# Cleanup in the three-block attention and FFN kernel: an unused completion semaphore in the first block, and the placement settings for work on the shared PSUM bank in the attention block

A Trainium2 kernel in raw Bass, reviewed for correctness before it was run.

## The reference

~~~python
import numpy as np
import jax
import jax.numpy as jnp
def _softmax(x, axis=-1):
    return jax.nn.softmax(x, axis=axis)
def _gelu(x):
    return jax.nn.gelu(x, approximate=True)
def _silu(x):
    return jax.nn.silu(x)
def _sigmoid(x):
    return jax.nn.sigmoid(x)
def _layernorm(x, axis=-1, eps=1e-05):
    m = jnp.mean(x, axis=axis, keepdims=True)
    v = jnp.var(x, axis=axis, keepdims=True)
    return (x - m) / jnp.sqrt(v + eps)
def _scatter_add(tgt, idx, src, axis=0):
    return tgt.at[idx].add(src)
def _segment_sum(src, seg, n):
    return jax.ops.segment_sum(src, seg, n)
kernel_name = 'mk_seq_preln_d1_jaxref_r4_537309'
def setup_inputs(seed: int=0):
    np.random.seed(seed)
    _w = jnp.asarray
    def _L0_attn_setup():
        import jax, jax.numpy as jnp
        import numpy as np
        B, T, E, H = (2, 512, 256, 16)
        D = E // H
        key = jax.random.key(seed)
        k = jax.random.split(key, 6)
        return {'x': jax.random.normal(k[0], (B, T, E), dtype=jnp.float32), 'w_att_val': jax.random.normal(k[1], (H, D, D), dtype=jnp.float32) * (6.0 / D) ** 0.5, 'wv_w': jax.random.normal(k[2], (E, E), dtype=jnp.float32) * E ** (-0.5), 'wv_b': jnp.zeros((E,), dtype=jnp.float32), 'out_w': jax.random.normal(k[3], (E, E), dtype=jnp.float32) * E ** (-0.5), 'out_b': jnp.zeros((E,), dtype=jnp.float32)}
    _L0_attn_in = _L0_attn_setup()
    def _L0_ffn_setup():
        import jax, jax.numpy as jnp
        import numpy as np
        BLOCK = 16
        _GRID = jnp.array([0.0, 0.5, 1.0, 1.5, 2.0, 3.0, 4.0, 6.0], dtype=jnp.float32)
        _MID = jnp.array([0.25, 0.75, 1.25, 1.75, 2.5, 3.5, 5.0], dtype=jnp.float32)
        def fp4_quant_dequant(x):
            shape = x.shape
            xb = x.reshape(shape[:-1] + (shape[-1] // BLOCK, BLOCK))
            scale = jnp.max(jnp.abs(xb), axis=-1, keepdims=True) / 6.0
            scale = jnp.maximum(scale, jnp.float32(1e-12))
            xn = xb / scale
            idx = jnp.searchsorted(_MID, jnp.abs(xn))
            q = _GRID[idx] * jnp.sign(xn) * scale
            return q.reshape(shape)
        def fp4_linear(x, w):
            xq = fp4_quant_dequant(x)
            wq = fp4_quant_dequant(w)
            return jnp.einsum('bsk,nk->bsn', xq, wq)
        key = jax.random.key(seed)
        k1, k2, k3, k4 = jax.random.split(key, 4)
        H, I = (256, 704)
        x = jax.random.normal(k1, (4, 1024, H), dtype=jnp.float32)
        w_gate = jax.random.normal(k2, (I, H), dtype=jnp.float32) * 0.02
        w_up = jax.random.normal(k3, (I, H), dtype=jnp.float32) * 0.02
        w_down = jax.random.normal(k4, (H, I), dtype=jnp.float32) * 0.02
        return {'x': x, 'w_gate': w_gate, 'w_up': w_up, 'w_down': w_down}
    _L0_ffn_in = _L0_ffn_setup()
    _d = {'L0_attn_x': _L0_attn_in['x'], 'L0_attn_w_att_val': _L0_attn_in['w_att_val'], 'L0_attn_wv_w': _L0_attn_in['wv_w'], 'L0_attn_wv_b': _L0_attn_in['wv_b'], 'L0_attn_out_w': _L0_attn_in['out_w'], 'L0_attn_out_b': _L0_attn_in['out_b'], 'L0_ffn_w_gate': _L0_ffn_in['w_gate'], 'L0_ffn_w_up': _L0_ffn_in['w_up'], 'L0_ffn_w_down': _L0_ffn_in['w_down']}
    _x0 = _d['L0_attn_x']
    _d['L0_attn_x'] = jax.random.normal(jax.random.fold_in(jax.random.key(seed), 1), (16, 512, 256), dtype=_x0.dtype)
    del _x0
    return _d
def reference(L0_attn_x, L0_attn_w_att_val, L0_attn_wv_w, L0_attn_wv_b, L0_attn_out_w, L0_attn_out_b, L0_ffn_w_gate, L0_ffn_w_up, L0_ffn_w_down):
    def _L0_attn_ref(x, w_att_val, wv_w, wv_b, out_w, out_b):
        import jax, jax.numpy as jnp
        import numpy as np
        B, T, E, H = (2, 512, 256, 16)
        D = E // H
        b, t, e = x.shape
        h, d, _ = w_att_val.shape
        x_h = x.reshape(b, t, h, d).transpose(0, 2, 1, 3)
        xw = jnp.einsum('bhtd,hde->bhte', x_h, w_att_val)
        att = jnp.einsum('bhte,bhse->bhts', xw, x_h) / jnp.sqrt(jnp.asarray(d, x.dtype))
        att = jax.nn.softmax(att, axis=-1)
        vx = x @ wv_w.T + wv_b
        vx = vx.reshape(b, t, h, d).transpose(0, 2, 1, 3)
        o = jnp.einsum('bhts,bhsd->bhtd', att, vx)
        o = o.transpose(0, 2, 1, 3).reshape(b, t, e)
        return o @ out_w.T + out_b
    def _L0_ffn_ref(x, w_gate, w_up, w_down):
        import jax, jax.numpy as jnp
        import numpy as np
        BLOCK = 16
        _GRID = jnp.array([0.0, 0.5, 1.0, 1.5, 2.0, 3.0, 4.0, 6.0], dtype=jnp.float32)
        _MID = jnp.array([0.25, 0.75, 1.25, 1.75, 2.5, 3.5, 5.0], dtype=jnp.float32)
        def fp4_quant_dequant(x):
            shape = x.shape
            xb = x.reshape(shape[:-1] + (shape[-1] // BLOCK, BLOCK))
            scale = jnp.max(jnp.abs(xb), axis=-1, keepdims=True) / 6.0
            scale = jnp.maximum(scale, jnp.float32(1e-12))
            xn = xb / scale
            idx = jnp.searchsorted(_MID, jnp.abs(xn))
            q = _GRID[idx] * jnp.sign(xn) * scale
            return q.reshape(shape)
        def fp4_linear(x, w):
            xq = fp4_quant_dequant(x)
            wq = fp4_quant_dequant(w)
            return jnp.einsum('bsk,nk->bsn', xq, wq)
        gate = fp4_linear(x, w_gate)
        y = fp4_linear(x, w_up)
        h = jax.nn.silu(gate) * y
        return fp4_linear(h, w_down)
    x = L0_attn_x
    x = x + _L0_attn_ref(_layernorm(x, axis=-1), L0_attn_w_att_val, L0_attn_wv_w, L0_attn_wv_b, L0_attn_out_w, L0_attn_out_b)
    x = x + _L0_ffn_ref(_layernorm(x, axis=-1), L0_ffn_w_gate, L0_ffn_w_up, L0_ffn_w_down)
    return x
_drawn_inputs = setup_inputs
def setup_inputs(seed=0):
    import zlib
    import numpy as np
    out = dict(_drawn_inputs(seed))
    spreads = {'L0_attn_wv_b': (0.0, 0.1), 'L0_attn_out_b': (0.0, 0.1)}
    factors = {}
    for name, (base, spread) in spreads.items():
        noise = np.random.default_rng([zlib.crc32(name.encode()), seed]).standard_normal(out[name].shape)
        drawn = base * np.exp(spread * noise) if base else spread * noise
        out[name] = jnp.asarray(drawn.astype(out[name].dtype))
    for name, factor in factors.items():
        out[name] = (out[name] * factor).astype(out[name].dtype)
    return out
~~~

## The kernel before

This version passed the check below.

Parts that the change does not touch are left out, as marked.

~~~python
import concourse.bass as bass
from concourse import mybir
from contextlib import ExitStack
F32 = mybir.dt.float32
F32R = mybir.dt.float32r
ALU = mybir.AluOpType
ACT = mybir.ActivationFunctionType
AX = mybir.AxisListType
P = 128
B, T, E = 16, 512, 256
H, D = 16, 16
I = 704
TT = T // P
TILES = B * TT
HALVES = E // P
HH = H // HALVES
QUAD = 4
QUADS = H // QUAD
BLK = 16
VW = 32
KM = 96
KS = KM + 2
FK = [(k * P, min(P, I - k * P)) for k in range((I + P - 1) // P)]
CH = I // 2
SHIFT_MIN = 2.0 ** 22 + 2
TIE_DOWN = 1.0 - 2.0 ** -22
SCALE_MIN = 1e-12
EPS = 1e-5
# ... lines 29 to 36 left out
def wait(eng, semaphore, count):
    if not (isinstance(count, int) and count <= 0):
        eng.wait_ge(semaphore, count)
def rounds(eng, body, first, loop, last, unroll=2):
    for n in range(first, unroll * loop[0]):
        body(n, n % 2)
# ... lines 43 to 47 left out
def build(nc, x, w_att, wv_w, wv_b, out_w, out_b, w_gate, w_up, w_down, out):
    def dram(name, shape, dt):
        return nc.dram_tensor(name, shape, dt, kind="Internal").ap()
# ... lines 51 to 56 left out
    with whole:
        def sb(name, shape, dt=F32, ctx=whole):
            return ctx.enter_context(nc.sbuf_tensor(name, shape, dt))
# ... lines 60 to 71 left out
        sems = {n: whole.enter_context(nc.semaphore(n)) for n in
# ... lines 73 to 97 left out
def first_block(nc, ctx, x, w_att, wv_w, wv_b, out_w, out_b, w_gate, w_up, w_down,
                xn, splits, v_dense, stats, mean_var, rstd, minus_half, eps, ident, x_all, out_T, out_bias,
                x_split, q_split, gate_up_kept, down_kept, sems, qw_high, qw_low, vw_high, vw_low, v_bias):
    def sb(name, shape, dt=F32):
        return ctx.enter_context(nc.sbuf_tensor(name, shape, dt))
    def pb(name, shape):
        return ctx.enter_context(nc.psum_tensor(name, shape, F32))
    def sem(name):
        return ctx.enter_context(nc.semaphore(name))
    NGU = 2 * I // P
    SPLIT, REST = I // P, I % P
    FULL = I // P
# ... lines 110 to 119 left out
    vw = sb("vw", [P, HALVES, E])
    ow = sb("ow", [P, HALVES, E])
    vw_dh = sb("vw_dh", [P, HALVES, E])
    vw_T = sb("vw_T", [P, HALVES, E])
    qw = sb("qw", [P, HALVES, P])
    turn_bank = [pb(f"turn_bank{k}", [P, 4, P]) for k in range(2)]
    x_bank = [pb(f"x_half{a}", [P, T]) for a in range(HALVES)]
    q_bank = [pb(f"q_half{a}", [P, T]) for a in range(HALVES)]
    v_bank = [pb(f"v_tiles{a}", [P, 2, E]) for a in range(2)]
    xh, xl, qh, ql = (splits[:, k] for k in range(4))
    bn_done, mv_done, rstd_base, rstd_done, xn_done, xh_done, qh_done = (
        sems[n] for n in ("bn_done", "mv_done", "rstd_base", "rstd_done", "xn_done", "xh_done",
                          "qh_done"))
    x_stored, q_stored = ([sems[f"{n}_stored{a}"] for a in range(HALVES)] for n in "xq")
    x_first, gu_loaded, dn_loaded, vw_loaded, ow_loaded, qw_loaded, bias_loaded, kept = (
        sem(n) for n in ("x_first", "gu_loaded", "dn_loaded", "vw_loaded", "ow_loaded", "qw_loaded",
                         "bias_loaded", "kept"))
    ident_zero, ident_made, qw_zero, consts = sem("ident_zero"), sem("ident_made"), sem("qw_zero"), sem("consts")
    vw_ordered, turned, moved = sem("vw_ordered"), sem("turned"), sem("moved")
    qw_high_done, qw_split, vw_high_done, vw_split = (
        sem(n) for n in ("qw_high_done", "qw_split", "vw_high_done", "vw_split"))
    x_turned, xl_done, q_made, ql_done, v_made, v_done = (
        sem(n) for n in ("x0_turned", "x0_low_done", "q0_made", "q0_low_done", "v0_made", "v0_done"))
    dn_quantized = sem("dn_quantized")
    amax_done, scale_done, inverse_done, units_done, mag_done, shifted, unshifted, quantized = (
        sem(n) for n in ("amax_done", "scale_done", "inverse_done", "units_done", "mag_done", "shifted",
                         "unshifted", "quantized"))
    def chunk(tiles, at, width, first):
        flat = [t[:, :, :].rearrange("p r e -> p (r e)")[:, at:at + width] for t in tiles]
        k = slice((first + at) // BLK, (first + at + width) // BLK)
        return (*flat, scale[:, k], inverse[:, k])
    GU_CHUNKS = [(r, min(4, NGU - r)) for r in range(0, NGU, 4)]
    CHUNKS = [chunk((gu, gu_units, gu_mag), r * E, n * E, 0) for r, n in GU_CHUNKS]
    CHUNKS.append(chunk((dn, dn_units, dn_mag), 0, HALVES * I, NGU * E))
    TURNS = [([vw_dh[:, n, a * P:(a + 1) * P] for a in range(HALVES) for n in range(HALVES)],
              vw_T[:, :, :], (vw_ordered, HALVES)),
             ([ow[:, n, a * P:(a + 1) * P] for a in range(HALVES) for n in range(HALVES)],
              out_T[:, :, :], (ow_loaded, 16))]
    GATE_UP_FROM = len(TURNS)
    for c, (r, n) in enumerate(GU_CHUNKS):
        for a in range(HALVES):
            TURNS.append(([gu[:, k, a * P:(a + 1) * P] for k in range(r, r + n)],
                          gate_up_T[:, a, r * P:(r + n) * P], (quantized, c + 1)))
    for n in range(HALVES):
        TURNS.append(([dn[:, n, at:at + w] for at, w in FK[0:4]], down_T[:, 0:4, n * P:(n + 1) * P],
                      (dn_quantized, 1)))
    for k, (at, w) in enumerate(FK[4:]):
        TURNS.append(([dn[:, n, at:at + w] for n in range(HALVES)], down_T[0:w, 4 + k, :],
                      (dn_quantized, 1)))
    with nc.Block() as block:
        @block.sync
        def _(sp):
            def load_x(at, n, loaded):
                sp.dma_start(x_all[:, at * TT:(at + n) * TT, :],
                             x[at:at + n].rearrange("b (s p) e -> p (b s) e", p=P)).then_inc(loaded, 16)
            def store(a, dst, high, low, stored):
                for k, t in enumerate((high, low)):
                    sp.dma_start(dst[0:1, a, k].rearrange("o d h t -> (o d h) t"), t[:, a, :].bitcast(F32))\
                      .then_inc(stored[a], 16)
# ... lines 179 to 184 left out
            sp.dma_start(gu[:, SPLIT + 1:NGU, :], w_up[P - REST:I, :].rearrange("(r p) e -> p r e", p=P))\
              .then_inc(gu_loaded, 16)
            sp.dma_start(v_bias[:, :], wv_b.partition_broadcast(P)).then_inc(bias_loaded, 16)
            sp.dma_start(dn[:, :, :], w_down.rearrange("(n p) k -> p n k", p=P)).then_inc(dn_loaded, 16)
            sp.dma_start(ow[:, :, :], out_w.rearrange("(n p) e -> p n e", p=P)).then_inc(ow_loaded, 16)
            sp.dma_start(out_bias[:, :], out_b.partition_broadcast(P)).then_inc(bias_loaded, 16)
            for a in range(HALVES):
                sp.wait_ge(xl_done, a + 1)
                store(a, x_split, xh, xl, x_stored)
            for a in range(HALVES):
                sp.wait_ge(ql_done, a + 1)
                store(a, q_split, qh, ql, q_stored)
            for c, (r, n) in enumerate(GU_CHUNKS):
# ... lines 198 to 209 left out
        def _(pool):
# ... lines 211 to 222 left out
            for d in range(2):
                pool.wait_ge(mv_done, TT * (d + 1))
                wait(pool, xn_done, TT * d)
                pool.tensor_tensor(rstd[:, :], mean_var[:, :, 1], eps[:, :], ALU.add).then_inc(rstd_base, 1)
                pool.wait_ge(rstd_base, d + 1)
                pool.tensor_tensor(rstd[:, :], rstd[:, :], minus_half[:, :], ALU.pow).then_inc(rstd_done, 1)
# ... lines 229 to 232 left out
        def _(act):
# ... lines 234 to 251 left out
            for a in range(HALVES):
                act.wait_ge(x_turned, a + 1)
                act.activation(xh[:, a, :], x_bank[a][:, :], ACT.Copy).then_inc(xh_done, 1)
            magnitude(0)
            for a in range(HALVES):
                act.wait_ge(q_made, a + 1)
                act.activation(qh[:, a, :], q_bank[a][:, :], ACT.Copy, scale=D ** -0.5).then_inc(qh_done, 1)
            magnitude(1)
# ... lines 260 to 267 left out
        def _(pe):
            def turn(n):
                src, dst, before = TURNS[n]
                pe.wait_ge(*before)
# ... lines 272 to 278 left out
            for a in range(HALVES):
                pe.wait_ge(xn_done, TT)
                for s in range(TT):
                    m = pe.transpose(x_bank[a][:, s * P:(s + 1) * P], xn[:, s, a * P:(a + 1) * P], ident[:, :])
                m.then_inc(x_turned, 1)
            pe.wait_ge(qw_split, HALVES)
            for a in range(HALVES):
                pe.wait_ge(xl_done, a + 1)
                terms = [(qw_low, xl), (qw_low, xh), (qw_high, xl), (qw_high, xh)]
                for k, (w, xs) in enumerate(terms):
                    m = pe.matmul(q_bank[a][:, :], w[:, a, :], xs[:, a, :], start=(k == 0),
                                  stop=(k == len(terms) - 1))
                m.then_inc(q_made, 1)
            turn(1)
            pe.wait_ge(vw_split, 1)
            for s in range(TT):
# ... lines 295 to 299 left out
                if s % 2 == 1:
                    m.then_inc(v_made, 1)
            for n in range(2, len(TURNS)):
                turn(n)
        @block.vector
        def _(dve):
# ... lines 306 to 314 left out
            def normalize(d):
                dve.wait_ge(rstd_done, d + 1)
                if d > 0:
                    dve.wait_ge(x_turned, HALVES)
                for s in range(TT):
                    normalized(dve, xn[:, s, :], x_all[:, d * TT + s:d * TT + s + 1, :], mean_var[:, s, 0:1],
# ... lines 321 to 341 left out
            def low_x(a):
                dve.wait_ge(xh_done, a + 1)
                dve.tensor_tensor(xl[:, a, :], x_bank[a][:, :], xh[:, a, :].bitcast(F32), ALU.subtract)\
                   .then_inc(xl_done, 1)
            def low_q(a):
                dve.wait_ge(qh_done, a + 1)
                dve.scalar_tensor_tensor(out=ql[:, a, :], in0=q_bank[a][:, :], scalar=D ** -0.5,
                                         in1=qh[:, a, :].bitcast(F32), op0=ALU.mult, op1=ALU.subtract)\
                   .then_inc(ql_done, 1)
            dve.wait_ge(x_first, 16)
            statistics(0)
# ... lines 353 to 372 left out
            dve.tensor_tensor(vw_low[:, :, :], vw_T[:, :, :], vw_high[:, :, :].bitcast(F32),
                              ALU.subtract).then_inc(vw_split, 1)
            low_x(1)
            scale_of(0)
            amax(1)
            invert(0)
            scale_of(1)
            in_units(0)
            invert(1)
            low_q(0)
            low_q(1)
            in_units(1)
            normalize(1)
            dve.wait_ge(dn_loaded, 16)
            amax(2)
            shift(0, mag_done, shifted)
            scale_of(2)
            dve.wait_ge(bias_loaded, 16)
            for a in range(2):
                dve.wait_ge(v_made, a + 1)
                dve.tensor_tensor(v_dense[:, 2 * a:2 * a + 2, :], v_bank[a][:, :, :],
                                  v_bias[:, :].unsqueeze(1).broadcast_to([P, 2, E]), ALU.add).then_inc(v_done, 1)
            invert(2)
            shift(0, shifted, unshifted)
            shift(1, mag_done, shifted)
            amax(3)
            in_units(2)
            scale_of(3)
            shift(1, shifted, unshifted)
            invert(3)
            shift(2, mag_done, shifted)
            in_units(3)
            shift(2, shifted, unshifted)
            shift(3, mag_done, shifted)
            shift(3, shifted, unshifted)
            dve.wait_ge(unshifted, len(CHUNKS))
            src, units, _, sc, _ = CHUNKS[-1]
            dve.tensor_tensor(blocks(src), blocks(units), spread(sc, BLK), ALU.mult).then_inc(dn_quantized, 1)
def attention_block(nc, ctx, x, max_rows, xn, splits, v_dense, stats, mean_var, rstd, minus_half, eps, ident,
                    x_all, out_T, out_bias, x_split, q_split, gate_up_kept, down_kept, sems,
                    qw_high, qw_low, vw_high, vw_low, v_bias):
    def sb(name, shape, dt=F32):
        return ctx.enter_context(nc.sbuf_tensor(name, shape, dt))
    def pb(name, shape):
        return ctx.enter_context(nc.psum_tensor(name, shape, F32))
    def sem(name):
        return ctx.enter_context(nc.semaphore(name))
# ... lines 420 to 434 left out
    misc = pb("misc", [P, T])
    stack_loaded = [sem(f"stack_loaded{g}") for g in range(QUADS)]
    max_loaded = [sem(f"max_loaded{g}") for g in range(QUADS)]
    bn_done, mv_done, rstd_base, rstd_done, xn_done, xh_done, qh_done = (
        sems[n] for n in ("bn_done", "mv_done", "rstd_base", "rstd_done", "xn_done", "xh_done",
                          "qh_done"))
    x_stored, q_stored = ([sems[f"{n}_stored{a}"] for a in range(HALVES)] for n in "xq")
    x_loaded, ffn_loaded = sem("x_loaded"), sem("ffn_loaded")
    STACK = 6 * 16
    zeros_set, pool_set, v_spread = sem("zeros_set"), sem("pool_set"), sem("v_spread")
    bias_added, max_stored = sem("bias_added"), sem("max_stored")
    m_ready, m_used, m_split, m_low, m_turned = (
        sem(n) for n in ("m_ready", "m_used", "m_split", "m_low", "m_turned"))
    s_ready, p_ready, pv_done, pv_saved = (
        sem(n) for n in ("s_ready", "p_ready", "pv_done", "pv_saved"))
    misc_ready, misc_used, recip_done = sem("misc_ready"), sem("misc_used"), sem("recip_done")
    LAST = B * QUADS - 1
    PRODUCTS = QUADS * QUAD * TT
    BANK = [0, 1, 2] * 13 + [1] + [0, 1, 2] * 8
    assert len(BANK) == PRODUCTS
    def bank_of(g, k):
        at = QUAD * TT * g + k
        return BANK[at], next(d for d in range(1, PRODUCTS) if BANK[(at - d) % PRODUCTS] == BANK[at])
    IN_STEP = {(0, 0): "x0", (0, 1): "q0", (0, 2): "rows3", (0, 3): "turn0",
               (1, 0): "turn1", (1, 1): "proj0", (1, 2): "rows0", (1, 3): "proj1",
               (2, 0): "x1", (2, 1): "q1", (2, 2): "rows1", (2, 3): "v0",
               (3, 0): "v1", (3, 2): "rows2"}
    ALL = list(IN_STEP.values())
    PREPARE = ("x0", "q0", "x1", "q1", "v0", "v1")
    FINISH = ("rows3", "turn0", "turn1", "proj0", "proj1")
    def stands(kind, b):
        if kind is None:
            return False
        if not isinstance(b, int):
            return True
        return {0: kind not in FINISH, B - 1: kind not in PREPARE,
                B: kind in FINISH}.get(b, True)
    def use(kind, b):
        order = [k for k in ALL if stands(k, b)]
        if isinstance(b, int):
            before = sum(stands(k, n) for n in range(b) for k in ALL)
        else:
            before = len(ALL) * b - len(FINISH)
        return before + order.index(kind)
    def prepared(c):
        return not isinstance(c, int) or c < B
    MISC_PE = (3, 3)
    MISC_DVE = ((0, 3), (0, 3))
    MISC_ACT = 3
    STATS = [(0, 3), (1, 0), (1, 1), (1, 2)]
    AGGREGATE = (1, 3)
    NORMALIZE = [(2, 2), (2, 3), (3, 1), (3, 3)]
    POOL_SETS = [("zeros", 1), ("ones", 0), ("ones", 1), ("values", 0), ("zeros", 2), ("zeros", 3),
                 ("ones", 2), ("ones", 3)]
    SET_COUNT = {"zeros": 2, "ones": 1, "values": 2 * QUADS}
    def pool_sets(kind, g):
        return sum(SET_COUNT[k] for k, _ in POOL_SETS[:POOL_SETS.index((kind, g)) + 1])
    with nc.Block() as block:
        @block.gpsimd
        def _(pool):
            def fill(n, at, value):
                wait(pool, pool_set, n)
                pool.memset(at, value).then_inc(pool_set, 1)
                return n + 1
            def set_up(sets, n):
                for kind, g in sets:
                    if kind == "zeros":
                        n = fill(n, q_stack[g][64:96, :, :].bitcast(F32), 0.0)
                        n = fill(n, x_stack[g][64:96, :, :].bitcast(F32), 0.0)
                    elif kind == "ones":
# ... lines 505 to 511 left out
            def deviation(d):
                pool.wait_ge(mv_done, TT * (d + 1))
                wait(pool, xn_done, TT * d)
                pool.tensor_tensor(rstd[:, :], mean_var[:, :, 1], eps[:, :], ALU.add).then_inc(rstd_base, 1)
                pool.wait_ge(rstd_base, d + 1)
                pool.tensor_tensor(rstd[:, :], rstd[:, :], minus_half[:, :], ALU.pow).then_inc(rstd_done, 1)
            def quad(b, g, first):
                i = QUADS * b + g
                if not first:
                    pool.wait_ge(misc_used, use("v1", b - 1) + 1)
                pool.wait_ge(xn_done, TT * (b + 1))
                if not first:
                    pool.wait_ge(pv_done, TT * (i - QUADS) + TT)
                at = x_all[:, bass.ds(i, 1), :].rearrange("p o e -> p (o e)")
                pool.tensor_tensor(at, at, out_bias[:, :], ALU.add).then_inc(bias_added, 1)
                pool.tensor_copy(v[g][:, :, :, 0:D], v_dense[:, :, g * QUAD * D:(g + 1) * QUAD * D]
                                 .rearrange("p s (h d) -> p s h d", d=D)).then_inc(v_spread, 1)
# ... lines 529 to 598 left out
        def _(pe):
# ... lines 600 to 614 left out
            def weigh_values(i, b, g, j, start):
# ... lines 616 to 623 left out
                m.then_inc(pv_done, 1)
            def prepare(half, kind, c):
                a = int(kind[1])
                if kind[0] == "x":
                    if half == 0:
                        pe.wait_ge(xn_done, TT * (c + 1))
                    for s in range(2 * half, 2 * half + 2):
                        m = pe.transpose(misc[:, s * P:(s + 1) * P], xn[:, s, a * P:(a + 1) * P], ident[:, :])
                elif kind[0] == "q":
                    terms = [(qw_low, xl), (qw_low, xh), (qw_high, xl), (qw_high, xh)]
                    for k in range(2 * half, 2 * half + 2):
                        w, xs = terms[k]
                        m = pe.matmul(misc[:, :], w[:, a, :], xs[:, a, :], start=(k == 0),
                                      stop=(k == len(terms) - 1))
                else:
                    s = 2 * a + half
                    terms = [(xs, w, n) for xs, w in ((xl, vw_low), (xl, vw_high), (xh, vw_low), (xh, vw_high))
                             for n in range(HALVES)]
                    for k, (xs, w, n) in enumerate(terms):
                        m = pe.matmul(misc[:, half * E:(half + 1) * E], xs[:, n, s * P:(s + 1) * P], w[:, n, :],
                                      start=(k == 0), stop=(k == len(terms) - 1))
                if half == 1:
                    m.then_inc(misc_ready, 1)
            def other(half, kind, b):
                k = use(kind, b)
                if half == 0 and not (isinstance(k, int) and k == 0):
                    pe.wait_ge(misc_used, k)
                if kind in PREPARE:
                    prepare(half, kind, b + 1)
                    return
                if kind[:4] == "rows":
                    g = int(kind[4])
                    if half == 0:
                        pe.wait_ge(pv_saved, QUADS * (b - (g == 3)) + g + 1)
                    for s in range(2 * half, 2 * half + 2):
                        m = pe.transpose(misc[:, s * P:(s + 1) * P], pv_rows[g % 2][:, s * P:(s + 1) * P],
                                         ident[:, :])
                elif kind[:4] == "turn":
                    a = int(kind[4])
                    for s in range(2 * half, 2 * half + 2):
                        m = pe.transpose(misc[:, s * P:(s + 1) * P], o_rows[:, s, a * P:(a + 1) * P],
                                         ident[:, :])
                else:
                    t = 2 * int(kind[4]) + half
                    for a in range(HALVES):
                        m = pe.matmul(misc[:, half * E:(half + 1) * E], o_T[a][:, t * P:(t + 1) * P],
                                      out_T[:, a, :], start=(a == 0), stop=(a == HALVES - 1))
                if half == 1:
                    m.then_inc(misc_ready, 1)
            def quad(b, g, first, last):
                i = QUADS * b + g
                start = first and g == 0
                ahead = not (last and g >= 2)
                ab, ag = b + (g + 2) // QUADS, (g + 2) % QUADS
                for j in range(TT):
                    kind = IN_STEP.get((g, j))
                    if j == 0:
                        pe.wait_ge(max_loaded[g], 16 * (b + 1))
                    for h in range(QUAD):
                        for half in range(2):
                            if h == MISC_PE[half] and stands(kind, b):
                                other(half, kind, b)
                        key_scores(i, g, j, h, start)
                        if ahead:
                            max_scores(i + 2, ab, ag, j, (h,), False)
                    if j > 0:
                        weigh_values(i, b, g, j - 1, start)
                    elif not start:
                        weigh_values(i - 1, b - (g == 0), (g - 1) % QUADS, TT - 1, False)
            def batch(b):
                for g in range(QUADS):
                    quad(b, g, isinstance(b, int) and b == 0, isinstance(b, int) and b == B - 1)
            pe.wait_ge(zeros_set, 2)
            for g in range(2):
                if g > 0:
                    pe.wait_ge(pool_set, pool_sets("zeros", g))
                for h in range(QUAD):
                    max_scores(g, 0, g, h, range(TT), g == 0)
            pe.wait_ge(pool_set, pool_sets(*POOL_SETS[-1]))
            batch(0)
            with pe.Fori(1, B - 2) as b:
                batch(b)
# ... lines 706 to 708 left out
            for kind in ("rows3", "turn0", "turn1", "proj0", "proj1"):
                for half in range(2):
                    other(half, kind, B)
        @block.scalar
        def _(act):
            def exponentials(i, g, j, start, heads):
                for h in heads:
                    act.wait_ge(s_ready, QUAD * (TT * i + j) + h + 1)
                    if h == 0 and not (start and j < 2):
                        act.wait_ge(pv_done, TT * i + j - 1)
                    act.activation(probs[j % 2][:, h, :], scores[bank_of(g, QUAD * j + h)[0]][:, :], ACT.Exp).then_inc(p_ready, 1)
            def save(i, g, start):
                act.wait_ge(pv_done, TT * i + TT)
                act.activation(pv_rows[g % 2][:, :], pv[:, :], ACT.Copy).then_inc(pv_saved, 1)
            def turn(kind, b):
                act.wait_ge(misc_ready, use(kind, b) + 1)
                act.activation(o_T[int(kind[4])][:, :], misc[:, :], ACT.Copy).then_inc(misc_used, 1)
            def high(kind, c):
                a = int(kind[1])
                act.wait_ge(misc_ready, use(kind, c - 1) + 1)
                stored = x_stored if kind[0] == "x" else q_stored
                wait(act, stored[a], 32 * c)
                if kind[0] == "x":
                    act.activation(xh[:, a, :], misc[:, :], ACT.Copy).then_inc(xh_done, 1)
                else:
                    act.activation(qh[:, a, :], misc[:, :], ACT.Copy, scale=D ** -0.5).then_inc(qh_done, 1)
            def quad(b, g, first):
                i = QUADS * b + g
                for j in range(TT):
                    exponentials(i, g, j, first and g == 0, range(0, MISC_ACT))
                    kind = IN_STEP.get((g, j))
                    if stands(kind, b) and kind[:4] == "turn":
                        turn(kind, b)
                    if stands(kind, b) and kind[0] in "xq":
                        high(kind, b + 1)
                    exponentials(i, g, j, first and g == 0, range(MISC_ACT, QUAD))
                    if j == 0 and not (first and g == 0):
                        save(i - 1, (g - 1) % QUADS, first)
            def load_x(c):
                act.dma_start(x_all[:, bass.ds(TT * c, TT), :],
                             x[bass.ds(c, 1)].rearrange("o (s p) e -> p (o s) e", p=P)).then_inc(x_loaded, 16)
            def batch(b):
                if prepared(b + 2):
                    load_x(b + 2)
                for g in range(QUADS):
                    quad(b, g, isinstance(b, int) and b == 0)
            batch(0)
            with act.Fori(1, B - 2) as b:
                batch(b)
            batch(B - 2)
            batch(B - 1)
            save(LAST, QUADS - 1, False)
            turn("turn0", B)
            turn("turn1", B)
        @block.vector
        def _(dve):
            def reduce_max(i, g, h, s):
                dve.wait_ge(m_ready, QUAD * TT * i + TT * h + s + 1)
                dve.tensor_reduce(neg_max[g % 2][:, TT * h + s:TT * h + s + 1], max_bank[bank_of(g, TT * h + s)[0]][:, :],
                                  AX.X, ALU.max, negate=True).then_inc(m_used, 1)
            def max_part(part, i, g, start):
                u, n = g % 2, QUAD * TT
                if part == 0:
                    dve.wait_ge(m_used, n * (i + 1))
                    if not start:
                        dve.wait_ge(m_turned, i - 1)
                    dve.tensor_copy(max_cols[u][:, 0:n].bitcast(F32R), neg_max[u][:, :]).then_inc(m_split, 1)
                elif part == 1:
                    dve.wait_ge(m_split, i + 1)
                    dve.tensor_tensor(max_cols[u][:, n:2 * n].bitcast(F32R), neg_max[u][:, :],
# ... lines 779 to 802 left out
            def prepare(kind, c):
                a, k = int(kind[1]), use(kind, c - 1)
                if kind[0] == "v":
                    dve.wait_ge(misc_ready, k + 1)
                    wait(dve, v_spread, QUADS * c)
                    dve.tensor_tensor(v_dense[:, 2 * a:2 * a + 2, :], misc[:, :].rearrange("p (s e) -> p s e", e=E),
                                      v_bias[:, :].unsqueeze(1).broadcast_to([P, 2, E]), ALU.add)\
                       .then_inc(misc_used, 1)
                elif kind[0] == "x":
# ... lines 812 to 815 left out
                else:
                    dve.wait_ge(qh_done, HALVES * c + a + 1)
                    wait(dve, q_stored[a], 32 * c)
                    dve.scalar_tensor_tensor(out=ql[:, a, :], in0=misc[:, :], scalar=D ** -0.5,
                                             in1=qh[:, a, :].bitcast(F32), op0=ALU.mult, op1=ALU.subtract)\
                       .then_inc(misc_used, 1)
            def other(part, kind, b):
                k = use(kind, b)
                if kind in PREPARE:
                    if part == 1:
                        prepare(kind, b + 1)
                    return
                if kind[:4] == "rows":
                    g = int(kind[4])
                    rows = misc[:, :].rearrange("p (s h c) -> p s h c", h=QUAD, c=VW)
                    if part == 0:
                        dve.wait_ge(misc_ready, k + 1)
                        dve.reciprocal(recip[:, :, :], rows[:, :, :, D]).then_inc(recip_done, 1)
                    else:
# ... lines 835 to 837 left out
                        dve.tensor_tensor(dst, rows[:, :, :, 0:D],
                                          recip[:, :, :].unsqueeze(3).broadcast_to([P, TT, QUAD, D]),
                                          ALU.mult).then_inc(misc_used, 1)
                elif part == 0:
                    dve.wait_ge(misc_ready, k + 1)
                    dve.wait_ge(bias_added, TT * b)
                    at = x_all[:, bass.ds(TT * (b - 1) + 2 * int(kind[4]), 2), :]
                    dve.tensor_tensor(at, misc[:, :].rearrange("p (s e) -> p s e", e=E), at, ALU.add)\
                       .then_inc(misc_used, 1)
            def quad(b, g, first, last):
                i = QUADS * b + g
                ahead = not (last and g >= 2)
                turning = not (last and g == 3)
                norm = prepared(b + 2)
                for j in range(TT):
                    for s in range(TT):
                        if s == 2 and norm and (g, j) == AGGREGATE:
                            aggregate_waits(b + 2)
                        if ahead:
                            reduce_max(i + 2, (g + 2) % QUADS, j, s)
                        if j == 0 and s < 3 and turning:
                            max_part(s, i + 1, (g + 1) % QUADS, first and g == 0)
                        for part, (later, at) in enumerate(MISC_DVE):
                            kind = IN_STEP.get(divmod(TT * g + j - later, TT))
                            if s == at and stands(kind, b) and kind[:4] != "turn":
                                other(part, kind, b)
                        if s == 2 and norm and (g, j) == AGGREGATE:
                            aggregate()
                        if s == 3 and norm and (g, j) in STATS:
                            statistics(b + 2, (STATS.index((g, j)),))
                        if s == 3 and norm and (g, j) in NORMALIZE:
                            normalize(b + 2, (NORMALIZE.index((g, j)),))
            def batch(b):
                for g in range(QUADS):
                    quad(b, g, isinstance(b, int) and b == 0, isinstance(b, int) and b == B - 1)
            for t in (q_stack[0], x_stack[0]):
                dve.memset(t[64:96, :, :].bitcast(F32), 0.0).then_inc(zeros_set, 1)
            for g in range(2):
                for h in range(QUAD):
                    for s in range(TT):
                        reduce_max(g, g, h, s)
                if g == 0:
                    for part in range(3):
                        max_part(part, g, g, True)
            batch(0)
            with dve.Fori(1, B - 2) as b:
# ... lines 884 to 886 left out
            for kind in ("rows3", "proj0", "proj1"):
                for part in range(2):
                    other(part, kind, B)
def ffn_block(nc, ctx, x_all, ident, minus_half, eps, gate_up_T, down_T, out):
    def sb(name, shape, dt=F32):
        return ctx.enter_context(nc.sbuf_tensor(name, shape, dt))
    def pb(name, shape):
        return ctx.enter_context(nc.psum_tensor(name, shape, F32))
    def sem(name):
        return ctx.enter_context(nc.semaphore(name))
# ... lines 897 to 909 left out
    y_bank = pb("y_bank", [P, E])
    f_bn, f_mv, f_base, f_rstd, f_xn = (sem(n) for n in ("f_bn", "f_mv", "f_base", "f_rstd", "f_xn"))
    x_step, x_mag_done, x_quantized = sem("x_step"), sem("x_mag_done"), sem("x_quantized")
    h_step, h_mag_done, h_quantized = sem("h_step"), sem("h_mag_done"), sem("h_quantized")
    x_turned, x_moved, gu_made, gate_done, h_made, h_turned, h_moved, y_made, y_added = (
        sem(n) for n in ("f_x_turned", "f_x_moved", "gu_made", "gate_done", "h_made", "h_turned",
                         "h_moved", "y_made", "y_added"))
    stored = sem("y_stored")
    MOVES = 3
    S = 6
    ROUNDS = (-4, (1, TILES // 4 - 1), TILES + 2, 4)
    def exists(n):
        return not isinstance(n, int) or 0 <= n < TILES
    with nc.Block() as block:
# ... lines 924 to 948 left out
        def _(dve):
# ... lines 950 to 972 left out
            def body(n, u):
# ... lines 974 to 1011 left out
                if exists(n - 2):
                    dve.wait_ge(y_made, n - 1)
                    at = x_all[:, bass.ds(n - 2, 1), :].rearrange("p o e -> p (o e)")
                    dve.tensor_tensor(at, y_bank[:, :], at, ALU.add).then_inc(y_added, 1)
                if has_h:
                    shift(n, hs[3], hs[2], hs[4], h_step, h_mag_done)
# ... lines 1018 to 1031 left out
        def _(act):
# ... lines 1033 to 1035 left out
            def body(n, u):
# ... lines 1037 to 1058 left out
                if exists(n + 2):
                    act.wait_ge(x_turned, n + 3)
                    act.activation(x_T[u][:, :, :], x_bank[:, :, :], ACT.Copy).then_inc(x_moved, 1)
            rounds(act, body, *ROUNDS)
        @block.tensor
        def _(pe):
            def turn_x(n, u):
                pe.wait_ge(x_quantized, n + 1)
                wait(pe, x_moved, n)
                for a in range(HALVES):
                    m = pe.transpose(x_bank[:, a, :], xq[u][:, a * P:(a + 1) * P], ident[:, :])
                m.then_inc(x_turned, 1)
            def gate_up(n, u):
                pe.wait_ge(x_moved, n + 1)
# ... lines 1073 to 1113 left out
_INS = ['L0_attn_x', 'L0_attn_w_att_val', 'L0_attn_wv_w', 'L0_attn_wv_b', 'L0_attn_out_w', 'L0_attn_out_b',
        'L0_ffn_w_gate', 'L0_ffn_w_up', 'L0_ffn_w_down']
_OUTS = [((16, 512, 256), 'float32')]
def kernel(**inputs):
# ... lines 1118 to 1123 left out
    for name in _INS:
        a = _np.ascontiguousarray(inputs[name])
        arrays[f"in_{name}_dram"] = a
        args.append(nc.dram_tensor(f"in_{name}_dram", a.shape, _mybir.dt.from_np(a.dtype), kind="ExternalInput").ap())
    for i, (shape, dtype) in enumerate(_OUTS):
        dt = _mybir.dt.from_np(_np.dtype(dtype))
        args.append(nc.dram_tensor(f"out_{i}_dram", shape, dt, kind="ExternalOutput").ap())
# ... lines 1131 to 1135 left out
~~~

## The change

The change simplifies the kernel without altering its schedule. In the first block, the addition that fills `v_dense` drops a completion semaphore, since the next block starts only after this one has ended. In the attention block, the separate placement settings for TensorE and ScalarE become one constant, `MISC_HEAD`, and VectorE's becomes the fixed test `s == TT - 1`. All three engines still place their work on the `misc` bank at the same point of each step as before.

~~~diff
--- before.py
+++ after.py
@@ -137,10 +137,10 @@
     ident_zero, ident_made, qw_zero, consts = sem("ident_zero"), sem("ident_made"), sem("qw_zero"), sem("consts")
     vw_ordered, turned, moved = sem("vw_ordered"), sem("turned"), sem("moved")
     qw_high_done, qw_split, vw_high_done, vw_split = (
         sem(n) for n in ("qw_high_done", "qw_split", "vw_high_done", "vw_split"))
-    x_turned, xl_done, q_made, ql_done, v_made, v_done = (
-        sem(n) for n in ("x0_turned", "x0_low_done", "q0_made", "q0_low_done", "v0_made", "v0_done"))
+    x_turned, xl_done, q_made, ql_done, v_made = (
+        sem(n) for n in ("x0_turned", "x0_low_done", "q0_made", "q0_low_done", "v0_made"))
     dn_quantized = sem("dn_quantized")
     amax_done, scale_done, inverse_done, units_done, mag_done, shifted, unshifted, quantized = (
         sem(n) for n in ("amax_done", "scale_done", "inverse_done", "units_done", "mag_done", "shifted",
                          "unshifted", "quantized"))
@@ -390,9 +390,9 @@
             dve.wait_ge(bias_loaded, 16)
             for a in range(2):
                 dve.wait_ge(v_made, a + 1)
                 dve.tensor_tensor(v_dense[:, 2 * a:2 * a + 2, :], v_bank[a][:, :, :],
-                                  v_bias[:, :].unsqueeze(1).broadcast_to([P, 2, E]), ALU.add).then_inc(v_done, 1)
+                                  v_bias[:, :].unsqueeze(1).broadcast_to([P, 2, E]), ALU.add)
             invert(2)
             shift(0, shifted, unshifted)
             shift(1, mag_done, shifted)
             amax(3)
@@ -477,11 +477,9 @@
             before = len(ALL) * b - len(FINISH)
         return before + order.index(kind)
     def prepared(c):
         return not isinstance(c, int) or c < B
-    MISC_PE = (3, 3)
-    MISC_DVE = ((0, 3), (0, 3))
-    MISC_ACT = 3
+    MISC_HEAD = 3
     STATS = [(0, 3), (1, 0), (1, 1), (1, 2)]
     AGGREGATE = (1, 3)
     NORMALIZE = [(2, 2), (2, 3), (3, 1), (3, 3)]
     POOL_SETS = [("zeros", 1), ("ones", 0), ("ones", 1), ("values", 0), ("zeros", 2), ("zeros", 3),
@@ -679,10 +677,10 @@
                     kind = IN_STEP.get((g, j))
                     if j == 0:
                         pe.wait_ge(max_loaded[g], 16 * (b + 1))
                     for h in range(QUAD):
-                        for half in range(2):
-                            if h == MISC_PE[half] and stands(kind, b):
+                        if h == MISC_HEAD and stands(kind, b):
+                            for half in range(2):
                                 other(half, kind, b)
                         key_scores(i, g, j, h, start)
                         if ahead:
                             max_scores(i + 2, ab, ag, j, (h,), False)
@@ -734,15 +732,15 @@
                     act.activation(qh[:, a, :], misc[:, :], ACT.Copy, scale=D ** -0.5).then_inc(qh_done, 1)
             def quad(b, g, first):
                 i = QUADS * b + g
                 for j in range(TT):
-                    exponentials(i, g, j, first and g == 0, range(0, MISC_ACT))
+                    exponentials(i, g, j, first and g == 0, range(0, MISC_HEAD))
                     kind = IN_STEP.get((g, j))
                     if stands(kind, b) and kind[:4] == "turn":
                         turn(kind, b)
                     if stands(kind, b) and kind[0] in "xq":
                         high(kind, b + 1)
-                    exponentials(i, g, j, first and g == 0, range(MISC_ACT, QUAD))
+                    exponentials(i, g, j, first and g == 0, range(MISC_HEAD, QUAD))
                     if j == 0 and not (first and g == 0):
                         save(i - 1, (g - 1) % QUADS, first)
             def load_x(c):
                 act.dma_start(x_all[:, bass.ds(TT * c, TT), :],
@@ -856,11 +854,11 @@
                         if ahead:
                             reduce_max(i + 2, (g + 2) % QUADS, j, s)
                         if j == 0 and s < 3 and turning:
                             max_part(s, i + 1, (g + 1) % QUADS, first and g == 0)
-                        for part, (later, at) in enumerate(MISC_DVE):
-                            kind = IN_STEP.get(divmod(TT * g + j - later, TT))
-                            if s == at and stands(kind, b) and kind[:4] != "turn":
+                        kind = IN_STEP.get((g, j))
+                        if s == TT - 1 and stands(kind, b) and kind[:4] != "turn":
+                            for part in range(2):
                                 other(part, kind, b)
                         if s == 2 and norm and (g, j) == AGGREGATE:
                             aggregate()
                         if s == 3 and norm and (g, j) in STATS:
~~~

## The check

The check is the build for the chip, then a run in the instruction-level simulator with its race detector on. The run must end, and the outputs must be finite and agree with the reference within bounds. The ways it can end:

A. it passes
B. a data race: two accesses to the same memory (SBUF, PSUM or DRAM) that nothing orders, a PSUM bank conflict among them
C. a semaphore race: a wait that different increments can meet, or an increment or clear that is not ordered with a wait and can change what the wait sees
D. deadlock or hang: instructions wait on each other for ever, whether the build finds the cycle, the simulator stops, or the run times out
E. NaN or inf turns up in an output or on the way
F. wrong values: finite, but they differ from the reference by more than the check allows
G. a read of memory that was never written or still holds another tile's data, or an access out of bounds
H. the build refuses the kernel: no space, an operand or instruction that the hardware rules do not allow, or a check of the builder such as low-precision accumulation
I. the chip stops the program with an error

## The review, before the run

**Placement on TensorE.** The old `MISC_PE = (3, 3)` tested `h == MISC_PE[half]` for each half. Both halves therefore ran at h = 3, half 0 then half 1, before `key_scores`. The new `if h == MISC_HEAD and stands(kind, b)` followed by `for half in range(2)` emits the same two calls in the same place. `wait_ge(misc_used, k)` stays on half 0 and the `misc_ready` increment on half 1.

**Placement on VectorE.** `MISC_DVE = ((0, 3), (0, 3))` gave `later = 0` for both parts. `divmod(TT * g + j - 0, TT)` with TT = 4 and j < 4 is exactly `(g, j)`. The `at` value was 3, and `TT - 1` is 3. Part 0 still precedes part 1. Both follow `reduce_max` and `max_part` and precede the statistics and normalize pieces at s = 3. `aggregate()` runs only at s = 2, so it is unaffected.

At (3, 1), the one step with no kind, `stands(None, b)` returns False before `kind[:4]` is evaluated. "turn" kinds are still skipped on this engine.

**Placement on ScalarE.** `range(0, MISC_HEAD)` and `range(MISC_HEAD, QUAD)` are heads 0 to 2 and head 3, as with `MISC_ACT = 3`.

**Counts on `misc`.** `use`, `stands`, `IN_STEP`, PREPARE and FINISH are untouched. There are 14 kinds per full trip, so the thresholds for batch 0, the Fori trips, the last two batches and the tail are the same numbers. The instruction streams of the attention block should be identical, so deadlock, bank conflicts and buffer reuse there stand as in the passing version.

**Names.** Every visible use of `MISC_PE`, `MISC_DVE` and `MISC_ACT` was rewritten. `MISC_HEAD` is in the scope enclosing all the engine bodies. The six-name unpacking became five names against five strings, in matching order: `v_made` still takes `"v0_made"`. A use of an old name in an elided line would stop the build, but elided lines are said to be untouched by the change.

**`v_done`, the place that deserves the least trust.** This is the only real difference in emitted code. The DVE add into `v_dense` now signals nothing.

- No visible `wait_ge` names `v_done`, and the diff deletes no wait, so the increment ordered nothing before.
- The reader is Pool in the next block, `pool.tensor_copy(v[g]..., v_dense[...])`. For the first batch it waits only on `xn_done`, which normalize already raised to 8 in the first block. That wait is no proof that `v_dense` is written.
- The order must come from the end of the first `nc.Block()`. The passing version relied on that too, because it incremented a semaphore that nobody read.
- The residual risk is a block-end barrier that covers only instructions carrying an increment. By the Trainium skill's PSUM page, a drain waits until the engine is fully idle, whether or not its instructions signal. A barrier built on drains therefore covers the bare add.

**Other hazards around the bare add.**

- Its PSUM input is ordered by `dve.wait_ge(v_made, a + 1)`. Visible later PE work in the block goes through `turn`, which has its own banks: 2 turn, 2 x, 2 q and 2 v banks make eight.
- The two adds write disjoint halves of `v_dense`.
- `invert(2)` and the `shift` calls after it work on weight chunks, not on `v_dense`.
- The next writer of `v_dense`, `prepare("v0", 1)`, waits for `v_spread >= QUADS`. Pool raises that only after reading `v_dense` in the next block.
- `bias_loaded` still gates the read of `v_bias` as before.

**Numerics, shapes and space.** No operand, dtype or operation changes, and one semaphore fewer is allocated.

Chances: A 94%, B 2.5%, C 0.5%, D 0.5%, E 0.2%, F 0.3%, G 0.5%, H 1.3%, I 0.2%.

Forecast: A

## The result

The version passed the check.

## Which parts matter

Each of these was run through the same check:

- the change without its part at lines 141 to 142 (from `x_turned, xl_done, q_made, ql_done, v_made, v_done = (`) of the kernel before: passed the check

## Why

The change leaves the attention block's instruction streams as they were and takes one unread increment out of the first block.

**TensorE.** `MISC_PE` was `(3, 3)`, so the old inner loop called `other(0, ...)` and then `other(1, ...)` at h = 3, ahead of `key_scores`. The new test `if h == MISC_HEAD and stands(kind, b):` with `for half in range(2):` makes the same two calls at the same place. Two different entries in `MISC_PE` could not have been merged this way without moving a half. That was not run.

**VectorE.** In `MISC_DVE = ((0, 3), (0, 3))` both delays are 0. `divmod(TT * g + j - 0, TT)` is therefore `(g, j)`, and `s == TT - 1` is s == 3. Part 0, which for the `rows` and `proj` kinds waits on `misc_ready`, still comes before part 1, which for the `rows` kinds and the PREPARE kinds printed increments `misc_used`. A nonzero delay would have taken the kind from an earlier step, and `IN_STEP.get((g, j))` would then have moved the work.

The steps (3, 1) and (3, 3) have no kind. There `stands(None, b)` is False before `kind[:4]` is evaluated. With the two tests in the other order, the build would index `None`.

**ScalarE.** `MISC_ACT` was 3, so `range(0, MISC_HEAD)` and `range(MISC_HEAD, QUAD)` are still heads 0 to 2 and head 3.

**Counts on `misc`.** `IN_STEP`, `stands` and `use` are unchanged, with 14 kinds in a full trip. Every threshold on `misc_ready` and `misc_used` keeps its number.

**The add into `v_dense`.** This is the only call whose emitted instructions differ, apart from any renumbering of semaphores: they no longer carry `.then_inc(v_done, 1)`. The runs settle that nothing waited for that increment.

- With the whole change, `v_done` is no longer bound in `first_block`. A leftover use there would have stopped the build.
- With lines 141 to 142 kept as before, `v_done` exists but nothing raises it. A wait for 1 or more would never have been met, yet this run passed too.

The declaration itself is thus immaterial. Had the dropped increment been one that is awaited, such as `q0_low_done` behind `sp.wait_ge(ql_done, a + 1)`, the waiter would have hung.

The next reader of `v_dense` is Pool's `tensor_copy` in the attention block. In batch 0 its visible waits include `pool.wait_ge(xn_done, TT * (b + 1))`, which asks for 4. VectorE issues `normalize(1)` before the two adds, so that wait does not cover them.

The PSUM banks that the adds read are reused too. The first block's two turn, two x, two q and two v tensors take one bank each, all eight, so `misc` and the other PSUM tensors of the attention block must reuse banks. TensorE's visible work there starts behind `pe.wait_ge(zeros_set, 2)`, which two VectorE memsets raise, and these stand after the adds in VectorE's in-order queue. For `v_dense`, no printed wait of Pool's `quad` in batch 0 covers the adds, so that order must come from the boundary between the two `nc.Block()` bodies or from lines left out. The pass with the race detector on shows that the simulator sees an order without `v_done`.

**Not settled.** The code that ends a block is not printed, so its mechanism is unknown. No run separates the placement cleanup from the dropped increment, since both passing runs contain both. That the attention streams are identical follows from reading the visible lines, not from a comparison of the built programs.

## On a chip

The simulator pass leaves open whether, on a chip, the end of the first block waits until the now unsignalled VectorE adds have finished reading PSUM and landed in `v_dense` before Pool and TensorE proceed. The Trainium skill's PSUM page says a drain waits until its engine is fully idle, which would cover them, but nothing shown says that the block end is built on drains.

## The review in hindsight

The forecast was right. Two steps decided it: substituting the old constants, which gives the same calls in the same order on all three engines, and "the increment ordered nothing before", drawn from there being no visible wait on `v_done` and no wait deleted by the diff.

That second step has a firmer argument, which the review gave in general form under Names. The name itself disappears from the unpacking, so any surviving use of it in `first_block` would fail the build.

There is one slip and one small omission. The review called (3, 1) the one step with no kind, but (3, 3) has none either; `stands(None, b)` handles both alike. The review followed the bare add's write to `v_dense` across the block boundary but not its PSUM read. Its own count of eight banks shows that the attention block must reuse PSUM, so the read of `v_bank` must also be ordered against the next block's first TensorE writes; the block boundary and `pe.wait_ge(zeros_set, 2)` are the places to look. Its account of the barrier as built on drains was a supposition, though it was put as a conditional and its failure was named as the residual risk.

## What to carry to other kernels

When a semaphore increment is removed, look for any wait on it, then name what else orders that instruction's reads and writes, PSUM reads included, against the next users. A run that keeps the semaphore but never raises it is a good test: a forgotten waiter would hang. When several placement constants are folded into one, substitute the old values and check that each engine emits the same calls in the same order.
